# A change to a kernel

A Trainium2 kernel in raw Bass. Each change is traced through the code before it is run; then its result is given, and at the end why.

## The inputs

The reference program's inputs, by name, type and shape:

~~~text
x: float32 [64, 32, 512]
ctx_768: float32 [64, 257, 384]
L0_xattn_Wq: float32 [512, 1024]
L0_xattn_Wk: float32 [384, 1024]
L0_xattn_Wv: float32 [384, 1024]
L0_xattn_Wo: float32 [1024, 512]
L0_xattn_bo: float32 [512]
L0_attn_Wq: float32 [512, 1024]
L0_attn_Wk: float32 [512, 1024]
L0_attn_Wv: float32 [512, 1024]
L0_attn_Wo: float32 [1024, 512]
L0_attn_rel_bias_emb: float32 [32, 16]
L0_ffn_clip_x: float32 [1]
L0_ffn_clip_down: float32 [1]
L0_ffn_w_gate: float32 [1408, 512]
L0_ffn_w_up: float32 [1408, 512]
L0_ffn_w_down: float32 [512, 1408]
~~~

## The kernel

This version passes the check below. Parts that the changes do not touch are left out, as marked.

~~~python
from contextlib import ExitStack
import concourse.bass as bass
import numpy as np
from concourse import mybir
ALU = mybir.AluOpType
ACT = mybir.ActivationFunctionType
F32 = mybir.dt.float32
F32R = mybir.dt.float32r
BF16 = mybir.dt.bfloat16
I32 = mybir.dt.int32
AX_X = mybir.AxisListType.X
P = 128
EPS = 1e-5
RSQRT_SEED = 0x5F3759DF
ROUND = 1.5 * 2.0 ** 23
BUCKETS = 32
class Places:
    def __init__(self, nc, at):
        self.nc, self.at, self.end, self.where = nc, at, nc.sbuf_usable_end, {}
    def __call__(self, name, shape, dtype):
        size = int(np.prod(shape[1:])) * mybir.dt.size(dtype)
        self.where[name] = self.at
        t = self.nc.alloc_sbuf_tensor_at(name, shape, dtype, offset=self.at)
        self.at += -(-size // 32) * 32
        assert self.at <= self.end, (name, self.at, self.end)
        return t
def project_units():
    u = [(("XT", 0, i), ("s0", "s1", "t0", "t1")[i]) for i in range(4)]
    u += [(("WK", 0, c), ("q0", "q1", "o1")[c]) for c in range(3)]
    for s in range(4):
        u += [(("Q", s, j), ("o0", "o1")[j % 2]) for j in range(2)]
        u.append((("Q", s, 2), "o0"))
        if s == 0:
            u += [(("WK", 1, c), ("s0", "s1", "t0")[c]) for c in range(3)] + [(("RT",), "t1")]
        u.append((("Q", s, 3), "o1"))
        for gp in range(2):
            if gp:
                u += [(("Q", s, j), ("o0", "o1")[j % 2]) for j in range(4, 8)]
                if s < 3:
                    u += [(("XT", s + 1, i), ("s0", "s1", "t0", "t1")[i]) for i in range(4)]
                else:
                    u += [(("CT", "start", c), ("t0", "t1")[c]) for c in range(2)]
            for h4 in range(4):
                u += [(("QK", s, 4 * gp + h4, c, par), (("q0", "q1"), ("s0", "s1"), ("t0", "t1"))[c][par])
                      for c in range(3) for par in range(2)]
# ... lines 46 to 51 left out
def cross_units(section):
    u = []
    for b in range(4):
        u += [(("S", b, rg), ("s0", "s1", "q0", "q1")[rg]) for rg in range(4)]
# ... lines 56 to 68 left out
def split_only(units):
    return [u for u in units if u[0][0] in ("XT", "Q", "WK", "CT", "PT", "W")]
def split_only2(units):
    return [u for u in units if u[0][0] in ("XT", "A2")]
def bucket_one_hot(queries, keys, copies, together):
    hot = np.zeros((together, BUCKETS, keys // together, copies * queries), np.float32)
    half, exact = BUCKETS // 2, BUCKETS // 4
    for q in range(queries):
        for k in range(keys):
            far = abs(k - q)
            n = far
            if far >= exact:
                n = exact
                while n < half - 1 and far * far >= exact * exact << (n + 1 - exact):
                    n += 1
            hot[k % together, n + half * (k > q), k // together, q::queries] = 1.0
    return hot.reshape(together * BUCKETS, keys // together, copies * queries)
CHUNK_AT = (2, 4, 6, 7)
def self_units(group_chunks):
    u = [(("XT", 0, i), ("s0", "s1", "t0", "t1")[i]) for i in range(4)]
    u += [(("Q", 0, 0), "q0"), (("BIAS",), "t0")]
    chunk = 0
    for s in range(4):
# ... lines 92 to 105 stand in the diff
            if i == 0:
                u.append((("V2", s, 2, 0), "q0"))
            if i == 1:
                u.append((("V2", s, 3, 0), "q0"))
            if i == 2 and s < 3:
                u += [(("XT", s + 1, k), ("t1", "q0", "q1", "o0")[k]) for k in range(4)]
            if i == 3 and s < 3:
                u.append((("Q", s + 1, 0), "q0"))
            u.append((("WO2", s, i), "t0"))
            if i == 0:
                u.append((("V2", s, 2, 1), "q1"))
            if i == 1:
                u.append((("V2", s, 3, 1), "q1"))
    return u
def x_units():
    return [(("XQ", 0), "q0"), (("XQ", 1), "q1")]
def gate_up_units(last=False):
    u = [((w, i), (("s0", "s1", "t0"), ("o0", "o1", "t1"))[w == "U"][i % 3]) for i in range(11) for w in "GU"]
    return u + (x_units() if not last else [])
def down_units():
    u = []
    for n in range(4):
        u += [(("DN", n, m), (("q0", "q1", "t0", "t1"), ("s0", "s1", "o0", "o1"))[n % 2][m]) for m in range(4)]
# ... lines 129 to 136 left out
def build_kernel(nc, x, ctx_768, Wq, Wk, Wv, Wo, bo, a_Wq, a_Wk, a_Wv, a_Wo, rel_emb, clip_x, clip_down,
                 w_gate, w_up, w_down, out):
    NB, SQ, D = x.shape
    SK, DC = ctx_768.shape[1:]
    INNER = Wq.shape[1]
    HEADS, DH = 16, 64
    assert INNER == HEADS * DH and SQ == 32 and SK == 2 * P + 1
    TOK = NB * SQ
# ... lines 145 to 152 left out
    hot_dram = nc.inline_tensor(bucket_one_hot(SQ, SQ, P // SQ, P // BUCKETS), name="bucket_one_hot").ap()
# ... lines 154 to 158 left out
    with ctx:
        def sem(name):
            return ctx.enter_context(nc.semaphore(name))
        BANKS = ["s0", "s1", "t0", "t1", "o0", "o1", "q0", "q1"]
# ... lines 163 to 182 left out
        PHASES = sb.at
        GROUP = 4
        GROUPS = TILES // GROUP
        WIDE = GROUP * P
        HB = 4 * KC * SQ
        raw = sb("raw", [P, 4, 4, HB], F32)
        wq_raw = nc.alloc_sbuf_tensor_at("wq_raw", [P, KD, INNER], F32, offset=PHASES)
        MIXED = sb.at
        qk = sb("qk", [P, 2, 4, KC, 4, P], F32R)
        HEADWORK = sb.at
        probs = [sb(f"probs{i}", [P, 4, SKP], F32) for i in range(2)]
        pT = sb("pT", [P, 2, 2, 512], F32R)
        cT1_at = sb.at
        cT1 = sb("cT1", [P, 2, KC, SKP], F32R)
        c_nat1 = sb("c_nat1", [P, 2, 2, DC], F32R)
        oT = sb("oT", [P, KC, HEADS, 4, SQ], F32)
# ... lines 199 to 206 left out
        assert early.at <= HEADWORK
        wkT = early("wkT", [P, 2, KI, DC], F32R)
        qT = early("qT", [P, 2, KI, GROUP, P], F32R)
        STAGED = early.at
        assert sb.at <= STAGED
# ... lines 212 to 218 left out
        wo_raw = nc.alloc_sbuf_tensor_at("wo_raw", [P, KI, D], F32, offset=sb.at)
# ... lines 220 to 223 left out
        assert sb.at >= early.where["x_in"]
        cT0_at = sb.at
        cT0 = sb("cT0", [P, 2, KC, SKP], F32R)
        c_nat0 = sb("c_nat0", [P, 2, 2, DC], F32R)
        assert sb.at >= early.where["x_nrm4"]
        sb.at = max(sb.at, early.at)
# ... lines 230 to 235 left out
        qk_dram = nc.dram_tensor("qk_by_tile", [TILES, P, 4, 4, HB], F32, kind="Internal").ap()
# ... lines 237 to 239 left out
        def low_part(name, shape):
            w2_raw[name] = nc.alloc_sbuf_tensor_at(f"w2{name}_raw", shape, F32, offset=sb.at)
# ... lines 242 to 250 left out
        q2 = [sb(f"q2_{i}", [P, GROUP, P], F32) for i in range(2)]
        k2 = [sb(f"k2_{i}", [P, GROUP, P], F32) for i in range(2)]
        pr2 = sb("pr2", [P, GROUP, HEADS, SQ], F32)
        pT2 = [sb(f"pT2_{i}", [P, HEADS, SQ], F32) for i in range(2)]
        sb.at += 2 * HEADS * SQ * 4
        v2 = [sb(f"v2_{i}", [P, INNER], F32) for i in range(2)]
        spare = Places(nc, sb.where["v2_1"])
        w_stage = nc.alloc_sbuf_tensor_at("w_stage", [P, 2, D], F32, offset=spare.at)
        wd_stage = spare("wd_stage", [P, HID], F32)
        w_nat = nc.alloc_sbuf_tensor_at("w_nat", [P, 2, D], BF16, offset=spare.at)
# ... lines 261 to 263 left out
        assert spare.at <= sb.at
        bias = sb("bias", [P, HEADS, SQ], F32)
        x_res2 = sb("x_res2", [P, D], F32)
        assert sb.at == CT0_AT
# ... lines 268 to 276 left out
        chosen = nc.alloc_sbuf_tensor_at("chosen", [P, SQ // KPB, P], F32, offset=CT1_AT)
        emb = nc.alloc_sbuf_tensor_at("emb", [P, KPB * HEADS], F32, offset=CT1_AT + P * SQ // KPB * 4)
# ... lines 279 to 293 left out
        assert sb.at <= CT0_AT + 2 * WIDE * KD * 4 and KD == NCH
# ... lines 295 to 297 left out
        assert spare.at <= sb.where["row"]
# ... lines 299 to 308 left out
        WQ_PARTS = (slice(0, 256), slice(256, 512), slice(512, 1024))
# ... lines 310 to 384 left out
        class Stage:
            def __init__(self, start, sections):
                self.sections, self.end = {}, dict(start)
                for name, units, t0, turns in sections:
                    places, per = numbered(units)[0], total((units, 1))
                    at = {b: self.end[b] - per[b] * t0 for b in BANKS}
                    self.sections[name] = (places, per, at)
                    self.end = {b: self.end[b] + per[b] * turns for b in BANKS}
            def __call__(self, unit, t=0, section="first"):
                places, _, _ = self.sections[section]
                b, n = places[unit]
                return b, self.before(b, t, section, n)
            def before(self, b, t, section, n=0):
                _, per, at = self.sections[section]
                return per[b] * t + (at[b] + n)
# ... lines 400 to 416 left out
        def empty(pe, place):
            b, n = place
            pe.wait_ge(drained[b], n + 1)
            return bank[b], filled[b]
        def full(eng, place):
            b, n = place
            eng.wait_ge(filled[b], n + 1)
            return bank[b], drained[b]
        def taken(eng, place):
            b, n = place
            eng.wait_ge(drained[b], n + 2)
# ... lines 428 to 430 left out
        def pe_group_x(pe, s):
            for i in range(GROUP):
                pe.wait_ge(s_xp, GROUP * s + i + 1)
                ps, done = empty(pe, project(("XT", s, i)))
# ... lines 435 to 437 left out
        def pe_group_q(pe, s, j):
            if j == 0:
                for i in range(GROUP):
                    taken(pe, project(("XT", s, i)))
            if s == 0 and j in (2, 4):
                pe.wait_ge(s_wqlo, j // 2 + 1)
            ps, done = empty(pe, project(("Q", s, j)))
# ... lines 445 to 449 left out
        def pe_first_q(pe):
            for i in range(GROUP):
                pe.wait_ge(copied[project(("XT", 0, i))[0]], SPLIT1(("XT", 0, i), 0, "project")[1] + 1)
            ps, done = empty(pe, project(("Q", 0, 0)))
            for part, moving in ((0, 0), (1, 0), (0, 1)):
                if part:
                    pe.wait_ge(s_wqlo, 1)
                if moving:
                    for i in range(GROUP):
                        taken(pe, project(("XT", 0, i)))
# ... lines 460 to 463 left out
        def pe_group_qk(pe, s, j):
            taken(pe, project(("Q", s, j)))
            if (s, j) == (0, 0):
                for r in range(2):
                    for c in range(KC):
                        taken(pe, project(("WK", r, c)))
            for c in range(KC):
                places = [empty(pe, project(("QK", s, j, c, par))) for par in range(2)]
                for part, moving in PARTS:
                    for par in range(2):
                        r = slice(64 * par, 64 * par + 64)
                        m = pe.matmul(places[par][0][:], wkT[r, part, j, c * P:(c + 1) * P], qT[r, moving, j, :, :],
                                      start=(part, moving) == (0, 0), stop=part == 1)
                        if part == 1:
                            m.then_inc(places[par][1], 1)
        def pe_start_weights(pe, r):
            pe.wait_ge(s_wk[r], 16)
            for c in range(KC):
                ps, done = empty(pe, project(("WK", r, c)))
# ... lines 483 to 488 left out
            ps, done = empty(pe, project(("RT",)))
# ... lines 490 to 516 left out
        def pe_ctxT_chunk(pe, place, keys, c):
            ps, done = empty(pe, place)
# ... lines 519 to 526 left out
        def wait_chunk(pe, t, b, section, c):
            if b:
                taken(pe, U1(("CT", b - 1, c), t, section))
# ... lines 530 to 532 left out
        def pe_scores(pe, t, b, rg, section):
# ... lines 534 to 537 left out
            ps, done = empty(pe, U1(("S", b, rg), t, section))
# ... lines 539 to 546 left out
        def pe_probsT(pe, t, b, section):
            pe.wait_ge(s_scaled, 8 * t + 2 * b)
            pe.wait_ge(s_normed, 8 * t + 2 * b)
            for k in range(2):
                ps, done = empty(pe, U1(("PT", b, k), t, section))
# ... lines 552 to 554 left out
        def pe_pv(pe, t, b, m, section):
            if m == 0:
                for k in range(2):
                    taken(pe, U1(("PT", b, k), t, section))
                pe.wait_ge(s_nat, 4 * t + b)
            ps, done = empty(pe, U1(("PV", b, m), t, section))
# ... lines 561 to 565 left out
        def pe_wv(pe, t, n, section):
            if n == 0:
                pe.wait_ge(s_wvo, 32)
                for m in range(KC):
                    taken(pe, U1(("PV", 0, m), t, section))
            ps, done = empty(pe, U1(("W", n), t, section))
            for h4 in range(4):
                for c in range(KC):
                    for par in range(2):
                        head, slot = 8 * n + 2 * h4 + par, (2 * n + par) * 4 + h4
                        i = pe.matmul(ps[64 * par:64 * par + 64, h4 * P:(h4 + 1) * P],
                                      wv[:, c, head * DH:(head + 1) * DH], oT[:, c, slot, :, :],
                                      start=c == 0, stop=c == KC - 1)
            i.then_inc(done, 1)
        def pe_wo(pe, t, section):
            pe.wait_ge(s_wolo, 4)
            for n in range(2):
                taken(pe, U1(("W", n), t, section))
            ps, done = empty(pe, U1(("WO",), t, section))
# ... lines 585 to 632 left out
        def act_high(act, place, out, in_):
            ps, _ = full(act, place)
# ... lines 635 to 643 left out
        def act_group_q(act, s, j):
            ps, _ = full(act, project(("Q", s, j)))
            nc.scalar.activation(flat(qT[:, 0, j, :, :]), ps[:], ACT.Copy,
                                 scale=QSCALE).then_inc(copied[project(("Q", s, j))[0]], 1)
        def act_group_qk(act, s, j):
            wait_slot(act, s, j)
            for c in range(KC):
                ps, free = full(act, project(("QK", s, j, c, 0)))
                nc.scalar.activation(staged[:, j % 4, :, 0, c * P:(c + 1) * P], tokens_of(ps), ACT.Copy).then_inc(free, 1)
# ... lines 653 to 656 left out
        def act_start_weights(act, r):
# ... lines 658 to 660 left out
            if r:
                ps, free = full(act, project(("RT",)))
                nc.scalar.activation(flat(rem_all[:]), ps[:, 0:KC * NB], ACT.Copy).then_inc(free, 1)
        def act_qk_high(act, t, rg):
            act.wait_ge(s_qraw, 16 * t + 16)
            nc.scalar.activation(qk[:, 0, rg, :, :, :].rearrange("p c b (h q) -> p h (c b) q", h=4),
                                 raw[:, :, rg, :].rearrange("p h (a q) -> p h a q", q=SQ), ACT.Copy).then_inc(s_qhi, 1)
        def act_last_scalars(act, t, b, section):
            if section == "first" and b == 0:
                taken(act, project(("RT",)))
            elif b == 0:
                act.wait_ge(drained["o1"], U1.before("o1", t, section, 1))
            elif section != "first" or b > 1:
                taken(act, U1(("PV", b - 1, 2), t, section))
# ... lines 675 to 717 left out
        def act_cross_tile(act, t, section):
            begun, more = section != "first", section != "last"
            def exp(b, rg):
                bk, _ = U1(("S", b, rg), t, section)
                act.wait_ge(s_max, 16 * t + (4 * b + rg + 1))
                nc.scalar.activation(probs[b % 2][:, rg, 0:SK], bank[bk][:, 0:SK], ACT.Exp, bias=nmax[:, rg:rg + 1],
# ... lines 724 to 813 left out
        def pool_first_self_norm(pool):
            G = nc.gpsimd
# ... lines 816 to 818 left out
            G.tensor_scalar(wide, var, EPS, None, ALU.add).then_inc(s_root, 1)
# ... lines 820 to 834 left out
        def rsqrt_of(ch, stats, ln, tiles):
# ... lines 836 to 839 left out
            ch.step(V.tensor_tensor(mean, stat(1), stat(4), ALU.add))
            ch.step(V.tensor_tensor(spread, stat(1), stat(4), ALU.subtract))
            ch.link(V.tensor_tensor(var, stat(2), stat(5), ALU.add))
            ch.step(V.tensor_scalar(mean, mean, 0.5, None, ALU.mult))
            ch.link(V.scalar_tensor_tensor(spread, spread, 0.25, spread, ALU.mult, ALU.mult))
            ch.link(V.scalar_tensor_tensor(var, var, 1.0 / D, spread, ALU.mult, ALU.add))
            ch.link(V.tensor_scalar(var, var, EPS, None, ALU.add))
            ch.step(V.tensor_scalar(half, var, 0.5, None, ALU.mult))
            ch.link(V.tensor_scalar(r.bitcast(I32), var.bitcast(I32), -0.5, float(RSQRT_SEED), ALU.mult, ALU.add))
            for _ in range(3):
                ch.link(V.tensor_tensor(y, r, r, ALU.mult))
                ch.link(V.scalar_tensor_tensor(y, y, -1.0, half, ALU.mult, ALU.mult))
                ch.link(V.scalar_tensor_tensor(r, y, 1.5, r, ALU.add, ALU.mult))
        def dve_group_rsqrt(dve, s):
            ch = Chain(dve, steps_before(s) + GROUP, s_lnp)
            rsqrt_of(ch, group_stats, group_ln, slice(0, GROUP))
# ... lines 856 to 864 left out
        def dve_group_q(dve, s, j):
            bk, _ = project(("Q", s, j))
            dve.wait_ge(copied[bk], SPLIT1(("Q", s, j), 0, "project")[1] + 1)
            nc.vector.scalar_tensor_tensor(flat(qT[:, 1, j, :, :]), bank[bk][:], QSCALE, flat(qT[:, 0, j, :, :]).bitcast(F32),
                                           ALU.mult, ALU.subtract).then_inc(drained[bk], 1)
        def dve_group_qk(dve, s, j):
            wait_slot(dve, s, j)
            for c in range(KC):
                ps, free = full(dve, project(("QK", s, j, c, 1)))
                nc.vector.tensor_copy(staged[:, j % 4, :, 1, c * P:(c + 1) * P], tokens_of(ps)).then_inc(free, 1)
# ... lines 875 to 883 left out
        def dve_qk_low(dve, t, rg, section=None):
            if section:
                full(dve, U1(("S", 3, rg), t - 1, section))
            dve.wait_ge(s_qhi, 4 * t + (rg + 1))
            part = [qk[:, i, rg, :, :, :].rearrange("p c b (h q) -> p h (c b) q", h=4) for i in range(2)]
            nc.vector.tensor_tensor(part[1], raw[:, :, rg, :].rearrange("p h (a q) -> p h a q", q=SQ), part[0].bitcast(F32),
                                    ALU.subtract).then_inc(s_qlo, 1)
        def dve_project_all(dve):
# ... lines 892 to 900 left out
            for s in range(GROUPS):
# ... lines 902 to 911 left out
                for j in range(4, 8):
# ... lines 913 to 915 left out
                    if s < GROUPS - 1 and j == 5:
                        for i in range(GROUP):
                            full(dve, project(("XT", s, i)))
# ... lines 919 to 939 left out
        def dve_wv(dve, t, n, section):
            part = slice(4 * n, 4 * n + 4)
            dve_cross_low(dve, ("W", n), t, section, flat(aT_low[:, part, :]), flat(aT_high[:, part, :]), 512)
        def dve_attended(dve, t, b, m, section):
            if m == 0:
                dve.wait_ge(s_last, 4 * t + b)
            ps, free = full(dve, U1(("PV", b, m), t, section))
            nc.vector.tensor_scalar(oT[:, m, :, (b - 1) % 4, :], ps[:].rearrange("p (s q) -> p s q", q=SQ),
                                    c_last[:, (b - 1) % 2, m:m + 1], None, ALU.add).then_inc(free, 1)
        def dve_x_out(dve, t, section):
            ps, free = full(dve, U1(("WO",), t, section))
            dve.wait_ge(s_xb, t)
            dve.wait_ge(s_out, 16 * t)
            nc.vector.tensor_tensor(x_out[:], ps[:], x_res[:], ALU.add).then_inc(free, 1)
        def dve_cross_tile(dve, t, section):
            begun, more = section != "first", section != "last"
            def row_max(b, rg):
                ps, _ = full(dve, U1(("S", b, rg), t, section))
                nc.vector.tensor_reduce(nmax[:, rg:rg + 1], ps[:, 0:SK], AX_X, ALU.max, negate=True).then_inc(s_max, 1)
            def inverse(b, rg):
                taken(dve, U1(("S", b, rg), t, section))
# ... lines 961 to 986 left out
            for b in range(0 if begun else 1, 4):
# ... lines 988 to 1036 left out
                if not more and b == 1:
                    dve_first_self_stats(dve, slice(0, 2))
                if not more and b == 2:
                    dve_first_self_stats(dve, slice(2, 4))
# ... lines 1041 to 1052 left out
        def pool_less_last(pool, t, b):
            i = b % 2
            pool.wait_ge(s_ctx[i], 64 * t + 32 * (b // 2 + 1))
            row_ = last_row[i][:].rearrange("p (a d) -> p a d", a=1).to_broadcast([P, 2, DC])
            nc.gpsimd.tensor_tensor(c_raw[i][:], c_raw[i][:], row_, ALU.subtract).then_inc(s_sub, 1)
        def pool_split(pool, t, b, section):
            i = b % 2
            if b > 1 or (b == 1 and section != "first"):
                full(pool, U1(("PV", b - 1, 2), t, section))
            elif b == 1:
                full(pool, project(("QK", GROUPS - 1, 7, KC - 1, 1)))
            elif section == "first":
                full(pool, project(("XT", GROUPS - 1, GROUP - 1)))
# ... lines 1066 to 1068 left out
            G = nc.gpsimd
            G.tensor_tensor(flat(c_nat[i][:, 0, :, :]), flat(c_raw[i][:]), zero.to_broadcast([P, 2 * DC]),
                            ALU.add).then_inc(s_chi, 1)
# ... lines 1072 to 1074 left out
        def pool_bias(pool, t):
            pool.wait_ge(s_wvo, 32)
            pool.wait_ge(s_xres, 16 * t)
            nc.gpsimd.tensor_tensor(x_res[:], x_res[:], bo_all[:], ALU.add).then_inc(s_xb, 1)
        def pool_qk_low(pool, t, rg):
            pool.wait_ge(s_qhi, 4 * t + (rg + 1))
            part = [qk[:, i, rg, :, :, :].rearrange("p c b (h q) -> p h (c b) q", h=4) for i in range(2)]
            nc.gpsimd.tensor_tensor(part[1], raw[:, :, rg, :].rearrange("p h (a q) -> p h a q", q=SQ),
# ... lines 1083 to 1104 left out
        def load_ctx(sp, batch, ahead):
# ... lines 1106 to 1108 left out
            last = keys[:, 2 * P:SK, :].rearrange("a k d -> (a k) d").to_broadcast([P, DC])
# ... lines 1110 to 1116 left out
        def sp_project_all(sp):
# ... lines 1118 to 1123 left out
            def load_wk(r):
                half = slice(512 * r, 512 * r + 512)
# ... lines 1126 to 1132 left out
            for i, clip in enumerate((clip_x, clip_down)):
                sp.dma_start(clips[:, i:i + 1], clip.rearrange("(a n) -> a n", a=1).to_broadcast([P, 1])).then_inc(s_clip, 16)
# ... lines 1135 to 1138 left out
            for s in range(GROUPS):
# ... lines 1140 to 1144 left out
                for j in range(8):
                    for c in range(KC):
                        for par in range(2):
                            taken(sp, project(("QK", s, j, c, par)))
                    pair = qk_dram[GROUP * s:GROUP * (s + 1), :, j % 4, 2 * (j // 4):2 * (j // 4) + 2, :]
                    sp.dma_start(pair.rearrange("t p r n -> p t (r n)"),
                                 staged[:, j % 4, :, :, :].rearrange("p t r n -> p t (r n)")).then_inc(s_staged[j % 4], 16)
                    if (s, j) == (GROUPS - 1, 4):
                        full(sp, project(("CT", "start", 2)))
# ... lines 1154 to 1161 left out
            full(sp, U1(("CT", 0, 2), 0, "first"))
# ... lines 1163 to 1166 left out
            sp.dma_start(bo_all[:], bo.rearrange("(a n) -> a n", a=1).to_broadcast([P, D])).then_inc(s_wvo, 16)
# ... lines 1168 to 1171 left out
        def sp_cross_tile(sp, t, section):
# ... lines 1173 to 1185 left out
            if not more:
                taken(sp, U1(("S", 3, 3), t, section))
# ... lines 1188 to 1191 left out
        def sp_x1(sp, t, section):
            taken(sp, U1(("WO",), t, section))
# ... lines 1194 to 1204 left out
        def own(unit):
            return U2(unit, 0, "self")
        def pe_self_x(pe, s, tiles=range(GROUP)):
            for i in tiles:
                pe.wait_ge(s_xp, GROUP * (GROUPS + s) + i + 1)
                ps, done = empty(pe, own(("XT", s, i)))
                for k in range(KD):
                    m = pe.transpose(ps[:, k * P:(k + 1) * P], x_in2[:, i, k * P:(k + 1) * P], ident[:])
                m.then_inc(done, 1)
        def pe_wide(pe, unit, w, j):
            ps, done = empty(pe, own(unit))
            for k in range(KD):
                for part, moving in PARTS:
                    m = pe.matmul(ps[:], (w2_high[w], w2_low[w])[part][:, k, j * P:(j + 1) * P], xnT2[:, moving, k, :, :],
                                  start=(k, part, moving) == (0, 0, 0), stop=(k, part) == (KD - 1, 1))
            m.then_inc(done, 1)
        def pe_self_q(pe, s, j):
            if j == 0:
                for i in range(GROUP):
                    taken(pe, own(("XT", s, i)))
            if (s, j) == (0, 0):
                pe.wait_ge(s_wlow, 2)
            pe_wide(pe, ("Q", s, j), "q", j)
        def pe_self_k(pe, s, j):
# ... lines 1229 to 1247 stand in the diff
            ps, done = empty(pe, own(("V2", s, i, n)))
            w = (w2_high["v"], w2_low["v"])
            for k in range(KD):
                for part, moving in PARTS:
                    m = pe.matmul(ps[:], xnT2[:, part, k, i, :], w[moving][:, k, 512 * n:512 * (n + 1)],
                                  start=(k, part, moving) == (0, 0, 0), stop=(k, part) == (KD - 1, 1))
            m.then_inc(done, 1)
        def pe_self_attended(pe, s, i):
            pe.wait_ge(s_pd, GROUP * s + i + 1)
            for n in range(2):
                taken(pe, own(("V2", s, i, n)))
            places = [empty(pe, own(("A2", s, i, b))) for b in range(4)]
            for head in range(HEADS):
                d, j = slice(64 * (head % 2), 64 * (head % 2) + 64), head // 2
                for b in range(4):
                    r = slice(SQ * b, SQ * b + SQ)
                    m = pe.matmul(places[b][0][d, j * SQ:(j + 1) * SQ], v2[i % 2][r, head * DH:(head + 1) * DH],
                                  pT2[i % 2][r, head, :], start=True, stop=True)
                    if head == HEADS - 1:
                        m.then_inc(places[b][1], 1)
        def pe_self_out(pe, s, i):
            if (s, i) == (0, 0):
                pe.wait_ge(s_wlow, 8)
            ps, done = empty(pe, own(("WO2", s, i)))
            w = (w2_high["o"], w2_low["o"])
            for b in range(4):
                taken(pe, own(("A2", s, i, b)))
# ... lines 1275 to 1279 left out
        def pe_turn_weights(pe, c):
            pe.wait_ge(s_wround, c + 1)
            if c >= FC:
                for part, chunks in enumerate((range(8), range(8, FC))):
                    ps, done = empty(pe, own(("DT", c - FC, part)))
                    for k in chunks:
                        m = pe.transpose(bf16_blocks(ps, 2 * D)[:, k % 8, :], wd_nat[:, k * P:(k + 1) * P], ident16[:])
                    m.then_inc(done, 1)
                return
            ps, done = empty(pe, own(("GUT", c)))
            for w in range(2):
                for k in range(KD):
                    m = pe.transpose(bf16_blocks(ps, 2 * D)[:, KD * w + k, :], w_nat[:, w, k * P:(k + 1) * P], ident16[:])
            m.then_inc(done, 1)
        def chunk_at(s, j):
            if j in CHUNK_AT and CHUNK_AT.index(j) < CHUNKS[s]:
                return sum(CHUNKS[:s]) + CHUNK_AT.index(j)
            return None
        def pe_self_all(pe):
            pe.wait_ge(s_id16, 1)
            pe.wait_ge(s_emb, 16 * (KPB + 1))
            ps, done = empty(pe, own(("BIAS",)))
            for k in range(SQ // KPB):
                n = KPB * HEADS
                m = pe.matmul(ps[:, k * n:(k + 1) * n], chosen[:, k, :], emb[:], start=True, stop=True)
            m.then_inc(done, 1)
            for s in range(GROUPS):
# ... lines 1307 to 1318 stand in the diff
                for i in range(GROUP):
                    pe_self_attended(pe, s, i)
                    if i < 2:
                        pe_self_v(pe, s, i + 2, 0)
                    if i == 2 and s < GROUPS - 1:
                        pe_self_x(pe, s + 1)
                    if i == 3 and s < GROUPS - 1:
                        pe_self_q(pe, s + 1, 0)
                    pe_self_out(pe, s, i)
                    if i < 2:
                        pe_self_v(pe, s, i + 2, 1)
        def act_copy(act, place, out):
            ps, free = full(act, place)
            nc.scalar.activation(out, ps[:], ACT.Copy).then_inc(free, 1)
        def act_self_x(act, s):
# ... lines 1334 to 1339 stand in the diff
        def act_self_v(act, s, i, n):
            act_copy(act, own(("V2", s, i, n)), v2[i % 2][:, 512 * n:512 * (n + 1)])
        def head_pairs(ps):
            return ps[:, 0:KI * SQ].rearrange("p (j q) -> p j q", q=SQ)
        def act_self_attended(act, s, i):
            for b in range(4):
                act_high(act, own(("A2", s, i, b)), aT2[:, 0, :, SQ * b:SQ * b + SQ], head_pairs)
        def act_exp(act, s, i):
            act.wait_ge(s_shift, GROUP * s + i + 1)
            nc.scalar.activation(pr2[:, i, :, :], pr2[:, i, :, :], ACT.Exp).then_inc(s_exp, 1)
        def act_round_weights(act, c):
            if c > FC:
                for part in range(2):
                    full(act, own(("DT", c - FC - 1, part)))
            elif c:
                full(act, own(("GUT", c - 1)))
            if c < FC:
                act.wait_ge(s_wclamp, 2 * c + 2)
                nc.scalar.activation(w_nat[:], w_stage[:], ACT.Copy, bias=-ROUND).then_inc(s_wround, 1)
            else:
                act.wait_ge(s_dclamp, c - FC + 1)
                nc.scalar.activation(wd_nat[:], wd_stage[:], ACT.Copy, bias=-ROUND).then_inc(s_wround, 1)
        def halves(ap):
# ... lines 1363 to 1368 left out
        def act_self_all(act):
            ps, free = full(act, own(("BIAS",)))
            nc.scalar.activation(bias[:].rearrange("p h k -> p k h"), ps[:].rearrange("p (k h) -> p k h", h=HEADS),
                                 ACT.Copy).then_inc(free, 1)
# ... lines 1373 to 1384 left out
                act_self_v(act, s, 0, 1)
                act_exp(act, s, 0)
                act.wait_ge(s_wgu, 16 * sum(CHUNKS[:s + 1]))
                act_self_v(act, s, 1, 0)
                act_exp(act, s, 1)
                act_self_v(act, s, 1, 1)
                act_self_attended(act, s, 0)
                act_exp(act, s, 2)
                act_self_v(act, s, 2, 0)
                act_self_v(act, s, 2, 1)
                act_exp(act, s, 3)
                act_self_attended(act, s, 1)
                act_self_v(act, s, 3, 0)
                act_self_v(act, s, 3, 1)
                act_self_attended(act, s, 2)
                if s < GROUPS - 1:
                    act_self_x(act, s + 1)
                act_self_attended(act, s, 3)
                if s < GROUPS - 1:
                    act_self_q(act, s + 1, 0)
        def own_low(dve, unit, out, high, in_):
            dve_low(dve, own(unit), SPLIT2(unit, 0, "self"), out, high, in_)
        def dve_self_x(dve, s, tiles=range(GROUP)):
# ... lines 1408 to 1426 stand in the diff
                            ALU.subtract).then_inc(s_shift, 1)
        def dve_self_probs(dve, s, i, ch):
            V = nc.vector
            dve.wait_ge(s_exp, GROUP * s + i + 1)
            ch.link(V.tensor_reduce(sum2[:], pr2[:, i, :, :], AX_X, ALU.add))
            ch.link(V.reciprocal(sum2[:], sum2[:]))
            ch.link(V.tensor_tensor(pr2[:, i, :, :], pr2[:, i, :, :],
                                    sum2[:].rearrange("p (h a) -> p h a", a=1).to_broadcast([P, HEADS, SQ]), ALU.mult))
            if s or i > 1:
                for b in range(4):
                    full(dve, own(("A2",) + ((s, i - 2) if i > 1 else (s - 1, i + 2)) + (b,)))
            V.transpose(pT2[i % 2][:], pr2[:, i, :, :]).then_inc(s_pd, 1)
        def dve_self_attended(dve, s, i):
            for b in range(4):
                q = slice(SQ * b, SQ * b + SQ)
                own_low(dve, ("A2", s, i, b), aT2[:, 1, :, q], aT2[:, 0, :, q], head_pairs)
        def dve_self_out(dve, s, i, ch2):
            V = nc.vector
            t = GROUP * s + i
            ps, free = full(dve, own(("WO2", s, i)))
            dve.wait_ge(s_xres, 16 * t + 16 * (TILES + 1))
            if t == 0:
                dve.wait_ge(s_out, 16 * (TILES + 1))
            if s and i == 0:
                dve.wait_ge(s_x3st, 16 * s)
            V.tensor_tensor(x_out4[:, i, :], ps[:], x_res2[:], ALU.add).then_inc(free, 1)
            taken(dve, own(("WO2", s, i)))
# ... lines 1454 to 1457 left out
        def dve_short_rsqrt(dve, i, ch2):
# ... lines 1459 to 1463 left out
            ch2.link(V.tensor_scalar(y, last_stats[:, 1:2], EPS, None, ALU.add))
            ch2.step(V.tensor_scalar(negative, y, -0.5, None, ALU.mult))
            ch2.link(V.tensor_scalar(r.bitcast(I32), y.bitcast(I32), -0.5, float(RSQRT_SEED), ALU.mult, ALU.add))
            for _ in range(3):
                ch2.link(V.scalar_tensor_tensor(y, r, negative, r, ALU.mult, ALU.mult))
                ch2.link(V.scalar_tensor_tensor(r, y, 1.5, r, ALU.add, ALU.mult))
# ... lines 1470 to 1484 left out
        def clamp(data, inverse, out, link):
            V = nc.vector
            link(V.tensor_scalar(data, data, inverse, 127.0, ALU.mult, ALU.min))
            return V.tensor_scalar(out, data, -128.0, ROUND, ALU.max, ALU.add)
# ... lines 1489 to 1505 left out
                                    None, ALU.mult))
            ch.link(V.reciprocal(wrow[:, 4:6], wrow[:, 2:4]))
            for w in range(2):
                clamp(w_stage[:, w, :], wrow[:, 4 + w:5 + w], w_stage[:, w, :], ch.link).then_inc(s_wclamp, 1)
        def bf16_blocks(ps, width):
            return ps[:].bitcast(BF16)[:, 0:width].rearrange("p (k n) -> p k n", n=P)
        def dve_turned(dve, c):
            if c:
                dve.wait_ge(s_wgu, 16 * c)
            units = [("GUT", c)] if c < FC else [("DT", c - FC, part) for part in range(2)]
            for part, unit in enumerate(units):
                ps, free = full(dve, own(unit))
                k = FC - 8 if part else 8
                nc.vector.tensor_scalar(w_turned[:, 8 * part:8 * part + k, :], bf16_blocks(ps, 2 * D)[:, 0:k, :], 1.0, None,
                                        ALU.mult).then_inc(free, 1)
        def dve_weight(dve, name):
            for h in range(2):
                raw_, high, low = (halves(a)[h] for a in (w2_raw[name], w2_high[name], w2_low[name]))
                dve.wait_ge(s_whigh, 2 * "qkvo".index(name) + h + 1)
                nc.vector.tensor_tensor(low, raw_, high.bitcast(F32), ALU.subtract).then_inc(s_wlow, 1)
        def dve_self_all(dve):
            ch, ch2 = Chain(dve, 0, s_dve), Chain(dve, 0, s_ln2)
# ... lines 1528 to 1535 stand in the diff
                    if j in (3, 5, 7) and chunk_at(s, j - 1) is not None:
                        dve_turned(dve, chunk_at(s, j - 1))
                    if j < 7 and chunk_at(s, j + 1) is not None:
                        dve_gate_up_weights(dve, chunk_at(s, j + 1), ch)
                    if j == 3 and more:
                        dve_group_stats(dve, GROUPS + s + 1, x_in2)
                    if j == 4 and s == 0:
                        dve_weight(dve, "v")
                    if j == 5 and more:
                        dve_group_rsqrt(dve, GROUPS + s + 1)
                    if j == 7 and more:
                        dve_group_norm(dve, GROUPS + s + 1, x_in2, x_in2)
                    if j == 6 and s == 0:
# ... lines 1549 to 1555 stand in the diff
                dve_self_max(dve, s, 2, ch)
                dve.wait_ge(s_wgu, 16 * sum(CHUNKS[:s + 1]))
                dve_self_attended(dve, s, 0)
                dve_self_probs(dve, s, 1, ch)
                dve_self_max(dve, s, 3, ch)
                dve_self_out(dve, s, 0, ch2)
                dve_self_attended(dve, s, 1)
                dve_self_probs(dve, s, 2, ch)
                dve_self_out(dve, s, 1, ch2)
                if not more:
                    dve_out_rsqrt(dve, slice(0, 2), ch2)
                dve_self_attended(dve, s, 2)
                if more:
                    dve_self_x(dve, s + 1)
                dve_self_probs(dve, s, 3, ch)
                dve_self_out(dve, s, 2, ch2)
                dve_self_attended(dve, s, 3)
                if not more:
                    dve_out_norm(dve, s, slice(0, 2), ch2)
                    dve_short_rsqrt(dve, 2, ch2)
                    dve_out_norm(dve, s, slice(2, 3), ch2)
                dve_self_out(dve, s, 3, ch2)
                if not more:
                    dve_short_rsqrt(dve, 3, ch2)
                    dve_out_norm(dve, s, slice(3, 4), ch2)
# ... lines 1581 to 1589 left out
        def store_turned(sp, c):
            if c < FC:
                taken(sp, own(("GUT", c)))
                sp.dma_start(wgu_dram[c], w_turned[:, 0:2 * KD, :].rearrange("p k n -> p (k n)")).then_inc(s_wgu, 16)
            else:
                for part in range(2):
                    taken(sp, own(("DT", c - FC, part)))
                sp.dma_start(wd_dram[c - FC], w_turned[:].rearrange("p k n -> p (k n)")).then_inc(s_wgu, 16)
        def sp_self_all(sp):
            load_chunk(sp, 0)
            full(sp, own(("BIAS",)))
            load_w2(sp, "v")
            load_w2(sp, "o")
            for s in range(GROUPS):
                more = s < GROUPS - 1
                if more:
                    for i in range(GROUP):
                        full(sp, own(("XT", s, i)))
# ... lines 1608 to 1620 left out
                for i in range(GROUP):
                    t = GROUP * s + i
                    taken(sp, own(("WO2", s, i)))
# ... lines 1624 to 1638 left out
        def tokens(half):
            return slice(2 * half, 2 * half + 2)
        def pe_x(pe, half, n, section, turn):
            pe.wait_ge(s_xround, 2 * turn + (half + 1))
            ps, done = empty(pe, U3(("XQ", half), n, section))
# ... lines 1644 to 1648 left out
        def pe_gate_up(pe, n, section):
            for b in ("q0", "q1"):
                pe.wait_ge(drained[b], U3.before(b, n, section, 1))
            for i in range(FC):
                for w in range(2):
                    ps, done = empty(pe, U3(("GU"[w], i), n, section))
# ... lines 1655 to 1660 left out
        def pe_ffn(pe):
            pe.wait_ge(s_wide, 1)
            ps, done = empty(pe, U3(("ROW",), 0, "first"))
# ... lines 1664 to 1672 left out
            for n in range(NCH):
                banks = [empty(pe, U3(("DN", n, m), 0, "down")) for m in range(4)]
# ... lines 1675 to 1690 left out
            for half in range(2):
                ps, done = empty(pe, U3(("DN", NCH - 1, 3 + half), 0, "down"))
# ... lines 1693 to 1696 left out
        def act_x_scale(act, half, turn):
# ... lines 1698 to 1700 left out
            nc.scalar.activation(x_stage[:, tokens(half), :], later[:, bass.ds(4 * turn, 2), :], ACT.Copy,
                                 scale=tiny[:, 7:8], bias=ROUND).then_inc(s_xscaled, 1)
        def act_x_round(act, half, turn):
            act.wait_ge(s_xclamp, 2 * turn + (half - 1))
            nc.scalar.activation(xq_nat[:, tokens(half), :], x_stage[:, tokens(half), :], ACT.Copy,
                                 bias=-ROUND).then_inc(s_xround, 1)
        def act_x_take(act, half, n, section, turn):
            ps, free = full(act, U3(("XQ", half), n, section))
# ... lines 1709 to 1712 left out
            nc.scalar.activation(dst, bf16_blocks(ps, 2 * D).rearrange("p (k t) n -> p k (t n)", t=2),
                                 ACT.Copy).then_inc(free, 1)
        def act_gate_up(act, n, section):
            for i in range(FC):
                empty(act, U3(("U", i), n, section))
                ps, free = full(act, U3(("G", i), n, section))
                nc.scalar.activation(silu[i % 4][:], ps[:], ACT.Silu, scale=gu_scale[:, i:i + 1]).then_inc(free, 1)
# ... lines 1720 to 1726 left out
        def act_ffn(act):
# ... lines 1728 to 1730 left out
            nc.scalar.activation(sd_wide[:], down_scale[:].rearrange("p (c a) -> p c a", a=1).to_broadcast([P, KD, P]),
# ... lines 1732 to 1735 left out
            nc.scalar.activation(x_stage[:, late, :], xn3_all[:, late, :], ACT.Copy, scale=tiny[:, 7:8],
                                 bias=ROUND).then_inc(s_x1, 1)
            act.wait_ge(s_x1, 1)
            nc.scalar.activation(xq_nat[:, late, :], x_stage[:, late, :], ACT.Copy, bias=-ROUND).then_inc(s_x1, 1)
# ... lines 1740 to 1747 left out
            for n in range(NCH):
                for p, (i0, i1) in enumerate(PIECES):
                    if (n, p) != (0, 0):
                        data = h_all[:, n, i0:i1, :]
                        nc.scalar.activation(data, data, ACT.Copy, scale=tiny[:, 11:12], bias=ROUND).then_inc(s_hscaled, 1)
                for p, (i0, i1) in enumerate(PIECES):
                    if on_scalar(n, p):
                        act.wait_ge(s_hscaled, len(PIECES) * n + p)
                        act.wait_ge(s_hround, len(PIECES))
                        nc.scalar.activation(hq[n][:, i0:i1, :], h_all[:, n, i0:i1, :], ACT.Copy,
                                             bias=-ROUND).then_inc(s_hneg, 1)
        def rounded_to_bf16(out, data, link):
            V = nc.vector
            link(V.tensor_scalar(out, data, -ROUND, 127.0, ALU.add, ALU.min))
            return V.tensor_scalar(out, out, -128.0, None, ALU.max)
        def dve_first_x(dve, ch):
            V = nc.vector
            early, late = tokens(0), tokens(1)
            ch.link(V.tensor_scalar(x_stage[:, early, :], xn3_all[:, early, :], tiny[:, 7:8], ROUND, ALU.mult, ALU.add))
# ... lines 1767 to 1769 left out
            ps, free = full(dve, U3(("XQ", 0), 0, "first"))
            V.tensor_copy(xqT[:, :, 0:256], bf16_blocks(ps, 2 * D).rearrange("p (k t) n -> p k (t n)", t=2)).then_inc(free, 1)
        def dve_gate_up(dve, n, section):
# ... lines 1773 to 1775 left out
            def h_max(i, count=2):
                taken(dve, U3(("U", i), n, section))
# ... lines 1778 to 1780 left out
            for i in range(FC):
                if i and section == "last":
                    h_max(i - 1, 1)
                taken(dve, U3(("G", i), n, section))
                ps, free = full(dve, U3(("U", i), n, section))
                V.scalar_tensor_tensor(h_of(i), ps[:], gu_scale[:, FC + i:FC + i + 1], silu[i % 4][:], ALU.mult,
                                       ALU.mult).then_inc(free, 1)
# ... lines 1788 to 1797 left out
        def dve_ffn(dve):
# ... lines 1799 to 1802 left out
            ch.link(V.tensor_scalar(tiny[:, 2:4], tiny[:, 0:2], 1.0, None, ALU.add))
# ... lines 1804 to 1823 left out
            def pieces(c):
                for p, (i0, i1) in enumerate(PIECES):
# ... lines 1826 to 1830 left out
                    if (c, p) == (0, 0):
                        ch.link(V.tensor_scalar(data, data, tiny[:, 11:12], ROUND, ALU.mult, ALU.add))
# ... lines 1833 to 1835 left out
            def scaled(k, m):
                ps, free = full(dve, U3(("DN", k, m), 0, "down"))
                if k >= 2:
                    dve.wait_ge(s_store[k % 2][m], 16)
                V.tensor_tensor(y_sb[k % 2][m][:], ps[:], row[:], ALU.mult).then_inc(free, 1)
            def summed(k, m):
                y = y_sb[k % 2][m]
                taken(dve, U3(("DN", k, m), 0, "down"))
                V.tensor_tensor(y[:], y[:], x2_all[:, 4 * k + m, :], ALU.add).then_inc(s_o, 1)
            pieces(0)
            taken(dve, U3(("ROW",), 0, "first"))
# ... lines 1847 to 1868 left out
            for half in range(2):
                part, place = slice(256 * half, 256 * half + 256), U3(("DN", 3, 3 + half), 0, "down")
                ps, free = full(dve, place)
                if half == 0:
                    dve.wait_ge(s_store[1][3], 16)
                V.tensor_tensor(y[:, part], ps[:, 0:256], row[:, part], ALU.mult).then_inc(free, 1)
                taken(dve, place)
                V.tensor_tensor(y[:, part], y[:, part], x2_all[:, TILES - 1, part], ALU.add).then_inc(s_o, 1)
        def pool_ffn(pool):
            G = nc.gpsimd
# ... lines 1879 to 1882 left out
        def sp_ffn(sp):
# ... lines 1884 to 1891 left out
            for half in range(2):
                part = slice(256 * half, 256 * half + 256)
# ... lines 1894 to 1913 left out
        def _(pool):
            G = nc.gpsimd
# ... lines 1916 to 1923 left out
            full(pool, U1(("S", 3, 3), TILES - 1, "last"))
# ... lines 1925 to 1983 left out
~~~

## The check

Each version is built for the chip and then run in the instruction-level simulator with its race detector on. The run must end, and the outputs must be finite and agree with the reference within bounds. A version can fail by a data race, a semaphore race, a deadlock, NaN or inf, wrong values, a read of memory that it has not written, or a refusal by the build. The simulator fills memory that was never written with NaN and refuses most reads of bytes that still belong to an earlier tile.

## Change 1, to the kernel above

~~~diff
--- before.py
+++ after.py
@@ -92,14 +92,14 @@
         for j in range(8):
             if j:
                 u.append((("Q", s, j), ("q0", "q1")[j % 2]))
-            if j:
-                u += [(("SC", s, j - 1, par), ("s0", "s1")[par]) for par in range(2)]
+            if j and j % 2 == 0:
+                u += [(("SC", s, j // 2 - 1, par), ("s0", "s1")[par]) for par in range(2)]
             u.append((("K", s, j), ("o0", "o1")[j % 2]))
             if j in CHUNK_AT and CHUNK_AT.index(j) < group_chunks[s]:
                 u += [(("GUT", chunk), "t1")] if chunk < 11 else [(("DT", chunk - 11, 0), "t1"), (("DT", chunk - 11, 1), "t0")]
                 chunk += 1
         u.append((("V2", s, 0, 0), "q0"))
-        u += [(("SC", s, 7, par), ("s0", "s1")[par]) for par in range(2)]
+        u += [(("SC", s, 3, par), ("s0", "s1")[par]) for par in range(2)]
         u += [(("V2", s, 0, 1), "q1"), (("V2", s, 1, 0), "q0"), (("V2", s, 1, 1), "q1")]
         for i in range(4):
             u += [(("A2", s, i, b), ("s0", "s1", "o0", "o1")[b]) for b in range(4)]
@@ -1229,19 +1229,21 @@
             if (s, j) == (0, 0):
                 pe.wait_ge(s_wlow, 4)
             pe_wide(pe, ("K", s, j), "k", j)
-        def pe_self_scores(pe, s, j):
-            taken(pe, own(("Q", s, j)))
-            taken(pe, own(("K", s, j)))
-            places = [empty(pe, own(("SC", s, j, par))) for par in range(2)]
-            for i in range(GROUP):
-                for par in range(2):
-                    r = slice(64 * par, 64 * par + 64)
-                    for b in range(4):
-                        rows_ = slice(SQ * b, SQ * b + SQ)
-                        m = pe.matmul(places[par][0][rows_, i * SQ:(i + 1) * SQ], q2[j % 2][r, i, rows_], k2[j % 2][r, i, rows_],
-                                      start=True, stop=True)
-                    if i == GROUP - 1:
-                        m.then_inc(places[par][1], 1)
+        def pe_self_scores(pe, s, pair):
+            places = [empty(pe, own(("SC", s, pair, par))) for par in range(2)]
+            for j in (2 * pair, 2 * pair + 1):
+                taken(pe, own(("Q", s, j)))
+                taken(pe, own(("K", s, j)))
+                for i in range(GROUP):
+                    at = (j % 2 * GROUP + i) * SQ
+                    for par in range(2):
+                        r = slice(64 * par, 64 * par + 64)
+                        for b in range(4):
+                            rows_ = slice(SQ * b, SQ * b + SQ)
+                            m = pe.matmul(places[par][0][rows_, at:at + SQ], q2[j % 2][r, i, rows_], k2[j % 2][r, i, rows_],
+                                          start=True, stop=True)
+                        if j % 2 and i == GROUP - 1:
+                            m.then_inc(places[par][1], 1)
         def pe_self_v(pe, s, i, n):
             if (s, i, n) == (0, 0, 0):
                 pe.wait_ge(s_wlow, 6)
@@ -1307,12 +1309,13 @@
                 for j in range(8):
                     if j:
                         pe_self_q(pe, s, j)
-                        pe_self_scores(pe, s, j - 1)
+                    if j and j % 2 == 0:
+                        pe_self_scores(pe, s, j // 2 - 1)
                     pe_self_k(pe, s, j)
                     if chunk_at(s, j) is not None:
                         pe_turn_weights(pe, chunk_at(s, j))
                 pe_self_v(pe, s, 0, 0)
-                pe_self_scores(pe, s, 7)
+                pe_self_scores(pe, s, 3)
                 pe_self_v(pe, s, 0, 1)
                 pe_self_v(pe, s, 1, 0)
                 pe_self_v(pe, s, 1, 1)
@@ -1334,6 +1337,9 @@
             for i in range(GROUP):
                 act_high(act, own(("XT", s, i)), xnT2[:, 0, :, i, :], lambda ps: ps[:].rearrange("p (k n) -> p k n", k=KD))
         def act_self_q(act, s, j):
+            if j and j % 2 == 0:
+                for par in range(2):
+                    full(act, own(("SC", s, j // 2 - 1, par)))
             act_copy(act, own(("Q", s, j)), flat(q2[j % 2][:]))
         def act_self_k(act, s, j):
             act_copy(act, own(("K", s, j)), flat(k2[j % 2][:]))
@@ -1408,19 +1414,22 @@
             for i in tiles:
                 own_low(dve, ("XT", s, i), xnT2[:, 1, :, i, :], xnT2[:, 0, :, i, :],
                         lambda ps: ps[:].rearrange("p (k n) -> p k n", k=KD))
-        def dve_self_scores(dve, s, j):
-            if (s, j) == (0, 0):
+        def dve_self_scores(dve, s, pair):
+            if (s, pair) == (0, 0):
                 taken(dve, own(("BIAS",)))
             for par in range(2):
-                head = 2 * j + par
-                ps, free = full(dve, own(("SC", s, j, par)))
-                nc.vector.tensor_tensor(pr2[:, :, head, :], ps[:, 0:GROUP * SQ].rearrange("p (t k) -> p t k", k=SQ),
-                                        bias[:, head:head + 1, :].to_broadcast([P, GROUP, SQ]), ALU.add).then_inc(free, 1)
+                ps, free = full(dve, own(("SC", s, pair, par)))
+                for j in (2 * pair, 2 * pair + 1):
+                    head = 2 * j + par
+                    scores = ps[:, j % 2 * GROUP * SQ:(j % 2 + 1) * GROUP * SQ].rearrange("p (t k) -> p t k", k=SQ)
+                    added = nc.vector.tensor_tensor(pr2[:, :, head, :], scores,
+                                                    bias[:, head:head + 1, :].to_broadcast([P, GROUP, SQ]), ALU.add)
+                added.then_inc(free, 1)
         def dve_self_max(dve, s, i, ch):
             V = nc.vector
             if i == 0:
                 for par in range(2):
-                    taken(dve, own(("SC", s, 7, par)))
+                    taken(dve, own(("SC", s, 3, par)))
             ch.link(V.tensor_reduce(mx2[:, i, :], pr2[:, i, :, :], AX_X, ALU.max))
             V.tensor_tensor(pr2[:, i, :, :], pr2[:, i, :, :],
                             mx2[:, i, :].rearrange("p (h a) -> p h a", a=1).to_broadcast([P, HEADS, SQ]),
@@ -1528,8 +1537,8 @@
             for s in range(GROUPS):
                 more = s < GROUPS - 1
                 for j in range(8):
-                    if j:
-                        dve_self_scores(dve, s, j - 1)
+                    if j and j % 2 == 0:
+                        dve_self_scores(dve, s, j // 2 - 1)
                     if j == 0 and s:
                         dve_out_rsqrt(dve, slice(0, GROUP), ch2)
                         dve_out_norm(dve, s - 1, slice(0, GROUP), ch2)
@@ -1549,7 +1558,7 @@
                         dve_weight(dve, "o")
                 if chunk_at(s, 7) is not None:
                     dve_turned(dve, chunk_at(s, 7))
-                dve_self_scores(dve, s, 7)
+                dve_self_scores(dve, s, 3)
                 dve_self_max(dve, s, 0, ch)
                 dve_self_max(dve, s, 1, ch)
                 dve_self_probs(dve, s, 0, ch)
~~~

### Trace

**Step 1. Hunks in diff order.**
- Unit list: the `SC` units become one per pair of j (0..3) and par, still on s0/s1. They are listed at j = 2, 4, 6 and after `V2 s,0,0`.
- `pe_self_scores`: takes `pair`, loops over two j and puts them side by side in one bank at column `at`. It increments `filled` once per par.
- `pe_self_all`: calls it at even j and with 3 at the end.
- `act_self_q`: new waits on `filled[s0]` and `filled[s1]` at even j.
- `dve_self_scores`: two adds per bank, with the increment of `drained` on the second.
- `dve_self_max`: waits on `SC s,3`.
- `dve_self_all`: calls at even j and with 3 at the end.

**Step 2. Do the place numbers match the issue order?** The list per j is Q(j), SC(j/2-1) at even j, K(j), chunk. PE runs `pe_self_q`, `pe_self_scores`, `pe_self_k`, `pe_turn_weights`. The tail is V2(0,0), SC 3, V2(0,1) in both. Within one group s0 receives SC 0, 1, 2, 3 and then A2 of four tiles. Each SC unit gets one `filled` increment (`if j % 2 and i == GROUP - 1`, once per par) and one `drained` increment (`added.then_inc(free, 1)`, once per par). Numbers come from `numbered(units)`, so the smaller total shifts every later wait alike. The counts agree.

**Step 3. Shapes and bank space.** `at = (j % 2 * GROUP + i) * SQ` gives 0, 32, 64, 96 for even j and 128, 160, 192, 224 for odd j. The last slice ends at 256 fp32 columns, 1024 of 2048 bytes. DVE reads `j % 2 * GROUP * SQ` to `(j % 2 + 1) * GROUP * SQ`: 0:128 and then 128:256, viewed as [P, 4, 32]. Heads are 2j+par. Pair 0, par 0 gives heads 0 and 2; par 1 gives 1 and 3; pair 3 gives 12, 14 and 13, 15. All 16 heads are written, each from the j that belongs to it.

**Step 4. Does `start=True` for the second j destroy the first j's scores?** The Trainium skill's PSUM page says that it clears the written-bits over bank and quadrant, not the data. Every score matmul is a complete group (`start=True, stop=True`) that is never added to, so columns 0:128 keep their values. The row tile is fixed by par, and each par has its own bank, so two row tiles never write one bank. The four b values are different column tiles with disjoint partitions. That layout is sound.

**Step 5. Is q2[0] overwritten before the pair reads it?** At j=2 PE issues Q(2) into q0 before SC 0, which reads q2[0] from Q(0) and q2[1] from Q(1). ACT could find Q(2) filled while SC 0 is still reading q2[0]. The new lines in `act_self_q` wait `full(act, own(("SC", s, j // 2 - 1, par)))` for both par before the copy. Each par's increment sits on the last matmul of that par, after both j, so both halves of q2[0] have been read. The same holds at j=4 and j=6.

For odd j, Q(3) is issued after SC 0, and matmuls complete in program order by the TensorE page. `filled` of Q(3) therefore implies that SC 0 has read q2[1]. K(2) and K(3) are also issued after SC 0, which covers k2[0] and k2[1]. At the group end, SC 3 reads Q(6), Q(7), K(6), K(7); Q(s+1,0) is issued much later, during attended tile 3, so j=0 needs no extra wait.

**Step 6. Are the operands ready?** For each j, PE waits `taken` on Q and K before its matmuls, so q2/k2 hold the copies of j. At pair 3, Q(7) and K(7) are waited for, and V2(0,0) comes between. V2(0,0) reuses q0, last held by Q(6), through `empty`. No gap there.

**Step 7. Can the new ACT wait close a cycle?** ACT at Q(2) needs SC 0. PE needs `taken` Q(0), Q(1), K(0), K(1), and s0/s1 free. The copies precede Q(2) on ACT if the loop goes Q, K by j; that loop is left out. The banks were last used by XT(0,0) and XT(0,1), or by A2(s-1,3,0) and A2(s-1,3,1), which DVE drains before its j loop of the group.

Middle trip: ACT at Q(4) needs SC 1, which needs SC 0 drained. DVE does that first thing at j=2. Before it lies only j=1 work such as `dve_gate_up_weights` for the chunk at 2, which feeds PE's turn after K(2).
DVE at j=3 waits for the chunk that PE turns after SC 0 and K(2), and that does not need SC 1.
Last trip: ACT at Q(6) needs SC 2, hence SC 1 drained at the start of DVE's j=4, ahead of `dve_weight(dve, "v")`. Its `s_whigh` wait, wherever ACT serves it, is not needed for that drain. SC 3 needs SC 2 drained at j=6, again first in the body. DVE's `dve_turned` for chunk 7 precedes SC 3 in DVE order, and PE turns that chunk before SC 3. No cycle appears in the printed lines.

**Step 8. Can PE block itself?** PE's Q(4) in q0 waits for Q(2) drained, which waits on SC 0, already issued. Q(3) in q1 waits for Q(1), taken earlier. K(2) in o0 waits for K(0), which SC 0 has already required. This is clear.

**Step 9. The unsignalled first add.** Only the second DVE add carries an increment. PE's refill of the bank waits on `drained`. The PSUM page calls the VectorE queue strict FIFO, so the second completion covers the first one's read. The two adds write different heads of pr2 and neither reads the other's output. `dve_self_max` reads pr2 after `taken(dve, own(("SC", s, 3, par)))` for both par, which come after all earlier adds. What remains is whether the race detector treats the first add in the same way.

**Step 10. DVE operands.** Each add has one PSUM input and one SBUF input with an SBUF fp32 output, which is legal. The bias copy is awaited at `(s, pair) == (0, 0)`, now first reached at j=2, before any read. Writes to pr2 now come later than before, so no earlier occupant of those bytes is hit sooner.

**Step 11. Semaphores and removed waits.** `filled[s0]` is incremented only by PE in order, and SC's `drained` only by DVE; ACT's extra readers are plain threshold waits. Any use of `("SC", s, 4..7, par)` in left-out lines cannot be seen; the printed users are all converted.

**Step 12. Weighing.** No fault was found. The riskiest new access is ACT's copy of Q(j) into q2[0] at even j while the pair matmuls read it. The wait on `SC s, j // 2 - 1` for both par closes it. Small doubts remain over left-out ACT order and the unsignalled add. The forecast is that the version passes.

Verdict before the run: it passes the check (chance of passing: 85 in 100).

### Result

The version passed the check. It also gave the right result on a Trainium2 chip.

## Why change 1 passed

A near version failed with a data race:

~~~text
RaceCondition: Single-core race (core 0)
READ(k2_0_112) without proper synchronization with prior op WRITE(k2_0_112) which is Activation instruction #1033, but this READ is only synchronized with Activation instructions through #1031.
Prior Instruction I-9952 : ACT Activation wait:S[filled_o0]>=129 out=[dt.float32@k2_0_112_set:[[512, 128], [1, 512]]] in=[dt.float32@psum_o0_set:[[512, 128], [1, 512]], 0, 1, 0] func=ActivationFunctionType.Copy  update:S[drained_o0]++1
[cut]
~~~

From that version to this one:

~~~diff
--- before.py
+++ after.py
@@ -1233,7 +1233,6 @@
             places = [empty(pe, own(("SC", s, pair, par))) for par in range(2)]
             for j in (2 * pair, 2 * pair + 1):
-                if j % 2:
-                    taken(pe, own(("Q", s, j)))
-                    taken(pe, own(("K", s, j)))
+                taken(pe, own(("Q", s, j)))
+                taken(pe, own(("K", s, j)))
                 for i in range(GROUP):
                     at = (j % 2 * GROUP + i) * SQ
~~~

The weakest point is the even `j` of a pair. Its score matmuls read `q2[0]` and `k2[0]`, which ACT copies out of PSUM. This version runs `taken(pe, own(("Q", s, j)))` and `taken(pe, own(("K", s, j)))` before the matmuls of each `j`.

The near version kept both waits under `if j % 2:`. Its even-`j` matmuls came first, before any wait in the function on the K copy. The Q copy was still covered: q0 is requested again, by Q(2), Q(4), Q(6) or V2(s,0,0), ahead of the pair, and `empty` waits for its drain. K(2·pair) sits in o0, and o0 is requested again only after the pair's scores.

The message matches: a READ of `k2_0` is not ordered with the ACT copy whose line says `wait:S[filled_o0]>=129` and `update:S[drained_o0]++1`. The reader is not printed; likely it is an even-`j` score matmul.

The rule is from the Trainium skill's architecture page: engines run in parallel and synchronize only through semaphores. The message shows the missing edge.

The `act_self_q` wait guards the opposite direction, overwriting `q2[0]` too early. A version without it was not run.

The trace in hindsight. The forecast was right. Step 6 decided it, by the waits for each j. Step 5 correctly closed the overwrite, which the final step ranked first, although the near version's race is the case of step 6.

Step 7 is false in one phrase: "Before it lies only j=1 work". For s > 0, DVE at j=0 also runs `dve_out_rsqrt` and `dve_out_norm`. These finish the previous group's output, so no cycle follows.

Step 7 also rested on the left-out ACT loop, and step 11 on left-out users of `SC`. The pass settles both doubts for the simulator, and step 9's doubt about the race detector. The correct chip result agrees.

To carry over. When matmuls of two steps are grouped under one PSUM place, check that each step's operand copies are awaited before that step's first matmul; a reused bank may cover one operand (Q in q0 here) and leave the other (K in o0) unordered.
